# A change to a kernel

A Trainium2 kernel in raw Bass. Each change is traced through the code before it is run; then its result is given, and at the end why.

## The inputs

From the reference program:

~~~python
kernel_name = 'mk_adaln_d1_jaxref_r4_fb3e24'
~~~

The reference program's inputs, by name, type and shape:

~~~text
L0_attn_x: float32 [1, 2048, 512]
L0_attn_Wqkv_w: float32 [1536, 512]
L0_attn_Wqkv_b: float32 [1536]
L0_ffn_gate_w: float32 [32, 512]
L0_ffn_Wg: float32 [32, 512, 192]
L0_ffn_Wu: float32 [32, 512, 192]
L0_ffn_Wd: float32 [32, 192, 512]
L0_ffn_cWg: float32 [16, 512, 128]
L0_ffn_cWu: float32 [16, 512, 128]
L0_ffn_cWd: float32 [16, 128, 512]
L0_c: float32 [1, 512]
L0_wmod: float32 [512, 3072]
~~~

## The kernel

This version passes the check below. Parts that the changes do not touch are left out, as marked.

~~~python
from contextlib import ExitStack
import numpy as np
import concourse.bass as bass
from concourse import mybir
F32 = mybir.dt.float32
F32R = mybir.dt.float32r
F16 = mybir.dt.float16
I32 = mybir.dt.int32
U32 = mybir.dt.uint32
ALU = mybir.AluOpType
ACT = mybir.ActivationFunctionType
AX = mybir.AxisListType
P = 128
T, D = 2048, 512
H, DH = 16, 32
KT = D // P
# ... lines 17 to 21 left out
SWAP = [(i + DH // 2) % DH for i in range(DH)]
# ... lines 23 to 26 left out
def mod_columns(nc, out, wmod, silu_c, ms=range(KT)):
    for m in ms:
        for k in range(KT):
            last = nc.tensor.matmul(out[:, m:m + 1], wmod[:, k, m * P:(m + 1) * P], silu_c[:, k:k + 1],
                                    start=(k == 0), stop=(k == KT - 1))
    return last
def mod_row(nc, out, wmod, silu_cb):
    for k in range(KT):
        last = nc.tensor.matmul(out[:, :], silu_cb[:, k], wmod[:, k], start=(k == 0), stop=(k == KT - 1))
    return last
def gate_floor(nc, dve, out, gate, scratch, step, before):
    n = [before]
    def link(ins):
        n[0] += 1
        ins.then_inc(step, 1)
        dve.wait_ge(step, n[0])
# ... lines 43 to 48 left out
def modulation_and_projection(nc, d, keep):
    with ExitStack() as ctx:
        sb = lambda name, shape, dt=F32: ctx.enter_context(nc.sbuf_tensor(name, shape, dt))
        sem = lambda name: ctx.enter_context(nc.semaphore(name))
        pb = lambda name: ctx.enter_context(nc.psum_tensor(name, [P, CH], F32))
        wmod = sb("wmod_sb", [P, 3, KT, D])
# ... lines 55 to 77 left out
        ident, mod_col, gate_row, v_all, x_all, silu_c, silu_cb = (
            keep[n] for n in ("ident", "mod_col", "gate_row", "v_all", "x_all", "silu_c", "silu_cb"))
        s_small = sem("small_loaded")
        s_wmod = [sem(f"wmod{g}_loaded") for g in GROUPS_1]
# ... lines 82 to 88 left out
        s_mod = sem("mod_done")
# ... lines 90 to 107 left out
        s_store = [sem(f"parts{i}_stored") for i in range(2)]
# ... lines 109 to 111 left out
        def _(sp):
# ... lines 113 to 115 left out
            wm = d["wmod"].rearrange("(k p) (g n) -> g p k n", p=P, n=D)
            xs = d["x"].rearrange("(c t p) n -> c p t n", p=P, t=4)
            sp.dma_start(x_all[:, 0:4], xs[0]).then_inc(s_x0, 16)
            for g in GROUPS_1[:2]:
                sp.dma_start(wmod[:, g], wm[g]).then_inc(s_wmod[g], 16)
# ... lines 121 to 123 left out
            for r in range(4):
                sp.dma_start(cos_t[DH * r:DH * r + DH, :], d["cos"]).then_inc(s_tab, 16)
                sp.dma_start(sin_t[DH * r:DH * r + DH, :], d["sin"]).then_inc(s_tab, 16)
            for c in range(1, NCH):
                sp.dma_start(x_all[:, 4 * c:4 * c + 4], xs[c]).then_inc(s_x, 16)
            sp.dma_start(wmod[:, 2], wm[2]).then_inc(s_wmod[2], 16)
            with sp.Fori(0, NCH) as c:
                for j in range(JOBS):
                    s, o = divmod(j, KT)
                    rows = slice(o * P, (o + 1) * P)
                    sp.wait_ge(s_hi, c * JOBS + j + 1)
                    sp.dma_start(d["qk_parts"][0, s, rows, bass.ds(c * CH, CH)], part_hi[:, j % 2].bitcast(F32)).then_inc(s_store[j % 2], 16)
                    sp.wait_ge(s_lo, c * JOBS + j + 1)
                    sp.dma_start(d["qk_parts"][1, s, rows, bass.ds(c * CH, CH)], part_lo[:, j % 2].bitcast(F32)).then_inc(s_store[j % 2], 16)
# ... lines 138 to 140 left out
        def _(pool):
# ... lines 142 to 145 left out
            nc.gpsimd.memset(v_all[:, :, :, DH:DH + 1], 1.0).then_inc(s_const, 1)
            nc.gpsimd.memset(eps_col[:, :], EPS).then_inc(s_const, 1)
            pool.wait_ge(s_silu, 1)
            nc.gpsimd.tensor_copy(silu_cb[:, :, :], silu_c[:, :].unsqueeze(2).to_broadcast([P, KT, P])).then_inc(s_sb, 1)
            pool.wait_ge(s_tab, 16 * 8)
            with pool.Fori(0, NCH) as c:
                for j in range(JOBS):
# ... lines 153 to 155 left out
                    nc.gpsimd.tensor_tensor(by_cos[:, j % 2], biased[:, j % 2], cos_t[:, bass.ds(c * CH, CH)],
# ... lines 157 to 195 left out
        def _(dve):
            def ln(c, first):
                if not first:
                    dve.wait_ge(s_x, (NCH - 1) * 16)
                for t in range(4):
                    nc.vector.bn_stats(stats[:, t], x_all[:, bass.ds(c * 4 + t, 1)].rearrange("p o n -> p (o n)")).then_inc(s_st, 1)
# ... lines 202 to 208 left out
                for t in range(4):
                    last = nc.vector.tensor_scalar(x_n[:, t], x_all[:, bass.ds(c * 4 + t, 1)].rearrange("p o n -> p (o n)"), meanvar[:, t, 0:1], rstd[:, t:t + 1],
                                                   ALU.subtract, ALU.mult)
                    last.then_inc(s_xn, 1)
            def mod_part(i):
                dve.wait_ge(s_mod, i + 1)
                nc.vector.tensor_scalar(mod_col[:, i], pm[i][:, 0:KT], float(i), None,
                                        ALU.add).then_inc(s_modc, 1)
            def chunk(c, last):
                for j in range(JOBS):
# ... lines 219 to 224 left out
                    nc.vector.tensor_tensor(swapped[:, j % 2], swapped[:, j % 2], sin_t[:, bass.ds(c * CH, CH)],
# ... lines 226 to 240 left out
                for t in range(4):
                    dve.wait_ge(s_pj, c * 12 + JOBS + t + 1)
                    nc.vector.tensor_tensor(v_all[:, bass.ds(c * 4 + t, 1), :, 0:DH].rearrange("p o h w -> p (o h) w"),
                                            pj[t % 4][:, :].rearrange("p (h w) -> p h w", w=DH),
                                            b_v[:, :].rearrange("p (h w) -> p h w", w=DH), ALU.add).then_inc(s_v, 1)
# ... lines 246 to 255 left out
            dve.wait_ge(s_mod, 3)
            gate_floor(nc, dve, gate_row[:, 0], pm[0][:, :], floor_t, s_flo, 0)
        @block.tensor
        def _(pe):
# ... lines 260 to 268 left out
            def chunk(c, b, first, last):
                for j in range(JOBS + 4):
# ... lines 271 to 274 left out
                    elif not first:
# ... lines 276 to 291 left out
            for g in GROUPS_1[:2]:
                pe.wait_ge(s_wmod[g], 16)
                mod_columns(nc, pm[g], wmod[:, g], silu_c).then_inc(s_mod, 1)
# ... lines 295 to 302 left out
            mod_row(nc, pm[0], wmod[:, 2], silu_cb).then_inc(s_mod, 1)
PAIRS = H // 2
BLK = 2 * NCH
QK_ROWS = 3 * DH
MASK = -56576.0
def block_pairs():
    return [(h, c, kt) for h in range(2) for c in range(NCH) for kt in range(0, 4 * c + 4, 2)]
def first_query(c, kt):
    return 0 if c == 0 and kt == 1 else max(0, (kt - 4 * c) * P)
# ... lines 312 to 315 left out
SLOTS = block_pairs()
UNITS = max_units()
LAST_OF_CHUNK = [n for n, (i, c, _) in enumerate(UNITS) if i % 4 == 3 and c == i // 4]
# ... lines 319 to 324 left out
def max_items():
    out = []
    for n in range(len(UNITS)):
        out.append(("unit", n))
        out += [("rows", cq) for cq, last in enumerate(LAST_OF_CHUNK) if n == last + 3]
    return out + [("rows", NCH - 1)]
ITEMS = max_items()
N_I = len(ITEMS)
ROWS_ITEM = [ITEMS.index(("rows", cq)) for cq in range(NCH)]
def items_of(slot):
    last = [N_I - 1] if slot == N_S - 1 else []
    span = UNIT_TO - UNIT_FROM + 1
    return [y for y in range(N_I - 1) if UNIT_FROM + y * span // (N_I - 1) == slot] + last
def ended_chunk(slot):
    h, c, kt = SLOTS[slot]
    return NCH * h + c if kt == 4 * c + 2 else None
def attention(nc, d, keep):
    with ExitStack() as ctx:
        sb = lambda name, shape, dt=F32: ctx.enter_context(nc.sbuf_tensor(name, shape, dt))
        sem = lambda name: ctx.enter_context(nc.semaphore(name))
        pb = lambda name, shape: ctx.enter_context(nc.psum_tensor(name, shape, F32))
        ident, v_all, x_all, gate_row, mod_col, silu_c, silu_cb = (
            keep[n] for n in ("ident", "v_all", "x_all", "gate_row", "mod_col", "silu_c", "silu_cb"))
        rows = QK_ROWS + 2
        q_st = [[sb(f"q_st{b}{h}", [rows, T], F32R) for h in range(2)] for b in range(2)]
        k_st = [[sb(f"k_st{b}{h}", [rows, T], F32R) for h in range(2)] for b in range(2)]
        v_h = [sb(f"v_h{h}", [P, TT, DH + 1]) for h in range(2)]
        probs = sb("probs", [P, KEEP_P, CH])
        o_t = sb("o_t", [P, 2, CH])
        wmod = sb("wmod_late", [P, 3, KT, D])
        floor_t = sb("floor_t2", [P, 2, D])
        ident16 = sb("ident16", [P, P], F16)
        mask16 = sb("mask16", [P, P], F16)
        fold = sb("fold", [P, DH + 1])
        max_part = sb("max_part", [P, 2, TT, NCH])
        max_q = sb("max_q", [P, 2, 4])
        neg_hi = sb("neg_hi", [P, 2, 4], F32R)
        neg_cols = sb("neg_cols", [P, 2, 2, 4])
        neg_rows = sb("neg_rows", [16, 2, P], F32R)
        rden = sb("rden", [P, 4])
        out_h = sb("out_h", [P, 4, DH])
        s_bank = pb("s_bank", [P, 2, CH])
        m_bank = pb("m_bank", [P, 2, 2, CH])
# ... lines 368 to 373 stand in the diff
        s_red = sem("max_reduced")
        s_mq = sem("max_of_chunk_done")
        s_nh = sem("neg_hi_done")
        s_nc = sem("neg_cols_done")
        s_mrow = [sem(f"neg_rows{c}_placed") for c in range(NCH)]
        s_s = sem("scores_done")
        s_exp = sem("exp_done")
        s_mask = sem("probs_masked")
        s_pv = sem("pv_done")
        s_oe = sem("o_t_copied")
        s_comb = sem("o_folded")
        s_rd = sem("denominator_done")
        s_norm = sem("normalized")
        s_og = sem("output_gated")
        s_x2 = sem("x_added")
        s_wmod = sem("wmod_late_loaded")
        s_mod = sem("mod_done2")
        s_modc = sem("mod_copied2")
        s_flo = sem("gate_floor2")
        block = ctx.enter_context(nc.Block())
        MASKED = [n for n, (h, c, kt) in enumerate(SLOTS) if kt >= 4 * c]
# ... lines 395 to 406 stand in the diff
                    for part in range(2):
                        r = h * 8 + part * 4
                        sp.dma_start(q_st[b][h][QK_ROWS + part:QK_ROWS + part + 1, cq * CH:(cq + 1) * CH].bitcast(F32),
                                     neg_rows[r:r + 4, cq % 2, :].bitcast(F32)).then_inc(s_mrow[cq], 16)
            def step(it, s, more):
                st = 2 * it + s
                place_max(st + 1, 1 - s, 0)
                place_max(st + 1, 1 - s, 1)
                if more:
                    sp.wait_ge(s_s, st * N_BLK + N_BLK // 2)
                    load(st + 2, s, 0)
                place_max(st + 1, 1 - s, 2)
                place_max(st + 1, 1 - s, 3)
# ... lines 420 to 428 stand in the diff
                place_max(0, 0, cq)
            with sp.Fori(0, PAIRS // 2 - 1) as it:
                for s in range(2):
                    step(it, s, True)
            step(PAIRS // 2 - 1, 0, False)
            for c in range(NCH):
                sp.wait_ge(s_mrow[c], PAIRS * 64)
        @block.gpsimd
        def _(pool):
            def copy_v(head, h):
                nc.gpsimd.tensor_copy(v_h[h][:, :, :], v_all[:, :, bass.ds(head, 1), :].rearrange("p t o w -> p t (o w)")
                                      ).then_inc(s_vh, 1)
            nc.gpsimd.memset(ident16[:, :], 0.0).then_inc(s_cst, 1)
            nc.gpsimd.memset(mask16[:, :], 0.0).then_inc(s_cst, 1)
            nc.gpsimd.memset(fold[:, :], 0.0).then_inc(s_cst, 1)
            pool.wait_ge(s_cst, 3)
            nc.gpsimd.affine_select(out=ident16[:, :], in_=ident16[:, :], compare_op=ALU.not_equal, fill=1.0,
                                    base=0, pattern=[[-1, P]], channel_multiplier=1).then_inc(s_cst, 1)
            nc.gpsimd.affine_select(out=mask16[:, :], in_=mask16[:, :], compare_op=ALU.is_ge, fill=MASK,
                                    base=0, pattern=[[-1, P]], channel_multiplier=1).then_inc(s_cst, 1)
            nc.gpsimd.affine_select(out=fold[:, :], in_=fold[:, :], compare_op=ALU.not_equal, fill=1.0,
                                    base=0, pattern=[[-1, DH + 1]], channel_multiplier=1).then_inc(s_cst, 1)
            pool.wait_ge(s_cst, 6)
            nc.gpsimd.affine_select(out=fold[:, :], in_=fold[:, :], compare_op=ALU.not_equal, fill=1.0,
                                    base=-P // 2, pattern=[[-1, DH + 1]], channel_multiplier=1).then_inc(s_cst, 1)
            pool.wait_ge(s_cst, 7)
            for h in range(2):
                copy_v(h, h)
            def step(st, first, last):
                for n in MASKED:
                    h, c, kt = SLOTS[n]
                    for j in range(2):
                        blk = 2 * n + j
                        wait_apart(pool, s_exp, st * N_BLK + blk + 1, s_cst)
                        q0 = first_query(c, kt + j)
                        w = (kt + j - 4 * c) * P + P - q0
                        tile = probs[:, blk % KEEP_P, q0:q0 + w]
                        nc.gpsimd.affine_select(out=tile, in_=tile, compare_op=ALU.is_ge, fill=0.0,
                                                base=P - w, pattern=[[1, w]], channel_multiplier=-1).then_inc(s_mask, 1)
                    if c == 0 and kt == 2:
                        if h == 0 and not first:
                            wait_apart(pool, s_pv, st * N_BLK, s_cst)
                            copy_v(2 * st + 1, 1)
                        if h == 1 and not last:
                            wait_apart(pool, s_pv, st * N_BLK + N_BLK // 2, s_cst)
                            copy_v(2 * st + 2, 0)
            step(0, True, False)
            with pool.Fori(0, PAIRS // 2 - 1) as it:
                for s in range(2):
                    step(2 * it + 1 + s, False, False)
            step(PAIRS - 1, False, True)
        @block.scalar
        def _(act):
            def copy_o(st, k, first):
                act.wait_ge(s_pv, st * N_BLK + pv_until(k))
                if not (first and k < 2):
                    act.wait_ge(s_comb, 8 * st + k - 1)
                nc.scalar.activation(o_t[:, k % 2], o_bank[:, k % 2], ACT.Copy).then_inc(s_oe, 1)
            def step(st, first, last):
                for n in range(N_S):
                    h, c, kt = SLOTS[n]
                    for j in range(2):
                        blk = 2 * n + j
                        act.wait_ge(s_s, st * N_BLK + blk + 1)
                        if not (first and blk < KEEP_P):
                            act.wait_ge(s_pv, st * N_BLK + blk - KEEP_P + 1)
                        q0 = first_query(c, kt + j)
                        nc.scalar.activation(probs[:, blk % KEEP_P, q0:], s_bank[:, blk % 2, q0:], ACT.Exp,
                                             scale=DH ** -0.5).then_inc(s_exp, 1)
                    if n >= PV_LAG and ended_chunk(n - PV_LAG) is not None:
                        copy_o(st, ended_chunk(n - PV_LAG), first)
                    if n == PV_LAG - 1 and not first:
                        copy_o(st - 1, 2 * NCH - 1, False)
                if last:
                    copy_o(st, 2 * NCH - 1, first)
            act.wait_ge(s_zero, 1)
            step(0, True, False)
            with act.Fori(0, PAIRS // 2 - 1) as it:
                for s in range(2):
                    step(2 * it + 1 + s, False, False)
            step(PAIRS - 1, False, True)
        @block.vector
        def _(dve):
            def reduce_unit(pair, y, u):
                i, c, w = UNITS[u]
                dve.wait_ge(s_max, pair * N_I + y + 1)
                nc.vector.tensor_reduce(max_part[:, :, i, c], m_bank[:, y % 2, :, 0:w], AX.X, ALU.max).then_inc(s_red, 1)
            def max_of_chunk(pair, cq):
                m = pair * NCH + cq
                dve.wait_ge(s_red, pair * N_I + ITEMS.index(("unit", LAST_OF_CHUNK[cq])) + 1)
# ... lines 519 to 526 left out
            def copy_rows(pair, y, cq, first):
                dve.wait_ge(s_max, pair * N_I + y + 1)
                if cq >= 2:
                    dve.wait_ge(s_mrow[cq - 2], (pair + 1) * 64)
                elif not first:
                    dve.wait_ge(s_mrow[cq + 2], pair * 64)
                nc.vector.tensor_copy(neg_rows[:, cq % 2], m_bank[0:16, y % 2, 0, 0:P]).then_inc(s_red, 1)
            def item(pair, y, first):
                what, arg = ITEMS[y]
                if what == "rows":
                    copy_rows(pair, y, arg, first)
# ... lines 538 to 541 left out
            def normalize(st, k, head):
                h, c = divmod(k, 4)
                dve.wait_ge(s_comb, 8 * st + k + 1)
                o = o_bank[:, k % 2, 0:4 * (DH + 1)].rearrange("p (i w) -> p i w", i=4)
                nc.vector.reciprocal(rden[:, :], o[:, :, DH]).then_inc(s_rd, 1)
                dve.wait_ge(s_rd, 8 * st + k + 1)
                nc.vector.tensor_tensor(out_h[:, :, :], o[:, :, 0:DH], rden[:, :].unsqueeze(2).to_broadcast([P, 4, DH]),
                                        ALU.mult).then_inc(s_norm, 1)
                dve.wait_ge(s_norm, 8 * st + k + 1)
                cols = bass.ds(head * DH, DH)
                nc.vector.tensor_tensor(out_h[:, :, :], out_h[:, :, :], gate_row[:, 0:1, cols].to_broadcast([P, 4, DH]),
# ... lines 553 to 557 left out
            nc.vector.memset(o_bank[:, :, :], 0.0).then_inc(s_zero, 1)
            for b in range(2):
                for h in range(2):
                    nc.vector.memset(k_st[b][h][QK_ROWS:QK_ROWS + 2, :].bitcast(F32), 1.0).then_inc(s_zero, 1)
            for y in range(N_I):
                item(0, y, True)
            for i in range(2):
                dve.wait_ge(s_mod, i + 1)
                nc.vector.tensor_scalar(mod_col[:, 2 + i], s_bank[:, i, 0:KT], float(i), None, ALU.add).then_inc(s_modc, 1)
            dve.wait_ge(s_mod, 3)
            gate_floor(nc, dve, gate_row[:, 1], o_bank[:, 1], floor_t, s_flo, 0)
            def step(st, first, last):
                for what, arg in timeline(first, last):
                    if what == "item":
                        item(st + 1, arg, False)
                    elif what == "fold":
                        normalize(st, arg, 2 * st + arg // NCH)
                    elif what == "fold before":
                        normalize(st - 1, arg, 2 * st - 2 + arg // NCH)
            step(0, True, False)
            with dve.Fori(0, PAIRS // 2 - 1) as it:
                for s in range(2):
                    step(2 * it + 1 + s, False, False)
            step(PAIRS - 1, False, True)
        @block.tensor
        def _(pe):
            def unit(pair, b, y, u):
# ... lines 585 to 587 left out
                for h in range(2):
                    r = slice(h * DH, (h + 1) * DH)
                    last = nc.tensor.matmul(m_bank[:, y % 2, h, 0:w], q_st[b][h][r, i * P:(i + 1) * P],
                                            k_st[b][h][r, c * CH:c * CH + w], start=True, stop=True)
# ... lines 592 to 596 left out
            def item(pair, b, y, first):
                if not (first and y < 2):
                    pe.wait_ge(s_red, pair * N_I + y - 1)
# ... lines 600 to 606 left out
            def scores(st, s, n, first):
                h, c, kt = SLOTS[n]
                for j in range(2):
                    blk = 2 * n + j
                    if not (first and blk < 2):
                        pe.wait_ge(s_exp, st * N_BLK + blk - 1)
                    q0 = first_query(c, kt + j)
                    nc.tensor.matmul(s_bank[:, blk % 2, q0:], k_st[s][h][:, (kt + j) * P:(kt + j + 1) * P],
                                     q_st[s][h][:, c * CH + q0:(c + 1) * CH], start=True, stop=True).then_inc(s_s, 1)
            def pv(st, n, first):
                h, c, kt = SLOTS[n]
                k = NCH * h + c
                masked = len([m for m in MASKED if m <= n])
                if kt >= 4 * c:
                    pe.wait_ge(s_mask, st * 2 * len(MASKED) + 2 * masked)
                else:
                    pe.wait_ge(s_exp, st * N_BLK + 2 * n + 2)
                if kt == 0:
                    if c == 0:
                        pe.wait_ge(s_vh, 2 * st + h + 1)
                    if not (first and k < 2):
                        pe.wait_ge(s_norm, 8 * st + k - 1)
                    elif k == 1:
                        pe.wait_ge(s_flo, 6)
                for j in range(2):
                    q0 = first_query(c, kt + j)
                    last = nc.tensor.matmul(o_bank[64 * j:64 * j + DH + 1, k % 2, q0:], v_h[h][:, kt + j, :],
                                            probs[:, (2 * n + j) % KEEP_P, q0:], start=(kt == 0), stop=(kt == 4 * c + 2))
                    last.then_inc(s_pv, 1)
            def fold_o(st, k):
                pe.wait_ge(s_oe, 8 * st + k + 1)
                for i in range(4):
                    last = nc.tensor.matmul(o_bank[:, k % 2, i * (DH + 1):(i + 1) * (DH + 1)], o_t[:, k % 2, i * P:(i + 1) * P],
                                            fold[:, :], start=True, stop=True)
                last.then_inc(s_comb, 1)
# ... lines 642 to 650 stand in the diff
                    pe.wait_ge(s_wmod, 48)
# ... lines 652 to 665 stand in the diff
                    elif what == "pv before":
                        pv(st - 1, arg, False)
# ... lines 668 to 684 stand in the diff
        if n < N_S:
            out.append(("scores", n))
        if not last:
            out += [("item", y) for y in items_of(n)]
        if n < FOLD_LAG:
            k = ended_chunk(n - FOLD_LAG)
            if not first and k is not None:
                out.append(("fold before", k))
        elif ended_chunk(n - FOLD_LAG) is not None:
            out.append(("fold", ended_chunk(n - FOLD_LAG)))
        if n < PV_LAG:
            if not first:
                out.append(("pv before", N_S + n - PV_LAG))
        elif n - PV_LAG < N_S:
            out.append(("pv", n - PV_LAG))
    return out
E_N, TOP = 32, 4
SLOT_TILE = 320
SUBS = [(0, P), (P, P), (2 * P, SLOT_TILE - 2 * P)]
REGION = -(-T // SLOT_TILE) * SLOT_TILE
N_MORE = REGION // SLOT_TILE - 1
CHUNKS = E_N // 2
# ... lines 707 to 711 left out
I_REST = I_BIG - P
# ... lines 713 to 716 left out
    sem = lambda name: ctx.enter_context(nc.semaphore(name))
# ... lines 718 to 726 left out
def load_expert(eng, d, keep, e, b):
    eng.dma_start(keep["w_gu"][b][:, :, :], d["w_gu"][bass.ds(e, 1)].rearrange("o (k p) n -> p (o k) n", p=P)
                  ).then_inc(keep["w_gu_loaded"][b], 16)
    w_d, loaded = keep["w_d"][b], keep["w_d_loaded"][b]
    eng.dma_start(w_d[:, 0, :], d["w_d"][bass.ds(e, 1), 0:P].rearrange("o p n -> p (o n)")).then_inc(loaded, 16)
    for rows in (slice(0, I_REST), slice(I_REST, 2 * I_REST)):
        eng.dma_start(w_d[rows, 1, :], d["w_d"][bass.ds(e, 1), P:I_BIG].rearrange("o p n -> p (o n)")).then_inc(loaded, 16)
def load_chunk(eng, d, keep, c):
    eng.dma_start(keep["c_gu"][:, :, :], d["w_gu_s"][bass.ds(c, 1)].rearrange("o (k p) n -> p (o k) n", p=P)
                  ).then_inc(keep["chunk_loaded"], 16)
    eng.dma_start(keep["c_d"][:, :], d["w_d_s"][bass.ds(c, 1)].rearrange("o p n -> p (o n)")
                  ).then_inc(keep["chunk_loaded"], 16)
def route(nc, d, keep):
    with ExitStack() as ctx:
        sb = lambda name, shape, dt=F32: ctx.enter_context(nc.sbuf_tensor(name, shape, dt))
        sem = lambda name: ctx.enter_context(nc.semaphore(name))
# ... lines 743 to 750 left out
        eps_col = sb("eps_col2", [P, 1])
# ... lines 752 to 770 left out
        before = sb("before", [P, P], F16)
# ... lines 772 to 793 left out
        s_gw = sem("gate_w_loaded")
        s_cst = sem("constants_set3")
        s_cst2 = sem("constants_set4")
# ... lines 797 to 799 left out
        s_mv = sem("meanvar_done2")
        s_std = sem("std_done2")
# ... lines 802 to 821 left out
        def _(sp):
            sp.dma_start(gate_w[:, :, :], d["gate_t"].rearrange("(k p) e -> p k e", p=P)).then_inc(s_gw, 16)
# ... lines 824 to 827 left out
            sp.wait_ge(s_cst, 5)
# ... lines 829 to 848 left out
        def _(pool):
            nc.gpsimd.iota(blank[:, :], [[0, 5], [1, P]], base=ROWS, channel_multiplier=0).then_inc(s_cst, 1)
            nc.gpsimd.memset(zero_rows[:, :], 0.0).then_inc(s_cst, 1)
            nc.gpsimd.memset(ones_h[:, :], 1.0).then_inc(s_cst, 1)
            nc.gpsimd.memset(eps_col[:, :], EPS).then_inc(s_cst, 1)
            nc.gpsimd.memset(ones_f[:, :], 1.0).then_inc(s_cst, 1)
            pool.wait_ge(s_cst, 5)
            nc.gpsimd.affine_select(out=before[:, :], in_=ones_h[:, :], compare_op=ALU.is_gt, fill=0.0,
                                    base=0, pattern=[[1, P]], channel_multiplier=-1).then_inc(s_cst2, 1)
            nc.gpsimd.iota(expert_no[:, :], [[1, E_N]], base=0, channel_multiplier=0,
                           allow_small_or_imprecise_dtypes=True).then_inc(s_cst2, 1)
            nc.gpsimd.iota(region_of[:, :], [[REGION, E_N]], base=0, channel_multiplier=0,
                           allow_small_or_imprecise_dtypes=True).then_inc(s_cst2, 1)
            nc.gpsimd.iota(row_no[:, :, :], [[1, TOP], [TOP * P, TT]], base=0, channel_multiplier=TOP).then_inc(s_cst2, 1)
            nc.gpsimd.iota(start_v[:, :, :], [[SLOT_TILE, N_MORE], [2 * REGION, CHUNKS]], base=SLOT_TILE,
                           channel_multiplier=0, allow_small_or_imprecise_dtypes=True).then_inc(s_cst2, 1)
            nc.gpsimd.iota(number_1[:, :], [[0, 1]], base=1, channel_multiplier=1,
                           allow_small_or_imprecise_dtypes=True).then_inc(s_cst2, 1)
            nc.gpsimd.iota(first_i[:, 0:1], [[0, 1]], base=0, channel_multiplier=1).then_inc(s_cst2, 1)
            nc.gpsimd.iota(first_i[:, 1:2], [[0, 1]], base=0, channel_multiplier=2 * REGION).then_inc(s_cst2, 1)
            pool.wait_ge(s_blank, 16)
            for c in range(NCH):
                b = c % 2
                pool.wait_ge(s_slot, c + 1)
                for t in range(4):
                    for k in range(TOP):
                        nc.gpsimd.indirect_dma_start(
                            out=d["slots"], out_offset=bass.IndirectOffsetOnAxis(ap=slot_i[:, c, k, t:t + 1], axis=0),
                            in_=row_no[:, k, 4 * c + t:4 * c + t + 1], in_offset=None).then_inc(s_scat, 16)
            pool.wait_ge(s_scat, 16 * TOP * TT)
        @block.scalar
        def _(act):
            def modulate(c, b):
                act.wait_ge(s_mv, c + 1)
                nc.scalar.activation(std[:, :], meanvar[:, :, 1], ACT.Sqrt, bias=eps_col[:, :]).then_inc(s_std, 1)
                for k in range(KT):
                    act.wait_ge(s_tp, c * KT + k + 1)
                    nc.scalar.activation(h_t[:, b, k], tp[k % 2][:, :], ACT.Identity, bias=mod_col[:, 2, k:k + 1],
                                         scale=mod_col[:, 3, k:k + 1]).then_inc(s_ht, 1)
            modulate(0, 0)
            for c in range(NCH):
                if c + 1 < NCH:
                    modulate(c + 1, (c + 1) % 2)
                act.wait_ge(s_d, c * 2 + 1)
                nc.scalar.activation(top_exp[:, :, :], top_logit[:, :, :], ACT.Exp).then_inc(s_e, 1)
        @block.vector
        def _(dve):
            spread_e = lambda ap: ap.unsqueeze(1).to_broadcast([P, 4, E_N])
            def normalize(c, b):
                for t in range(4):
                    nc.vector.bn_stats(stats[:, t], x_all[:, c * 4 + t]
                                       ).then_inc(s_st, 1)
                dve.wait_ge(s_st, c * 4 + 4)
                for t in range(4):
                    last = nc.vector.bn_aggr(meanvar[:, t], stats[:, t])
                last.then_inc(s_mv, 1)
                dve.wait_ge(s_std, c + 1)
                nc.vector.reciprocal(rstd[:, :], std[:, :]).then_inc(s_rs, 1)
                dve.wait_ge(s_rs, c + 1)
                for t in range(4):
                    nc.vector.tensor_scalar(x_n[:, b, t], x_all[:, c * 4 + t],
                                            meanvar[:, t, 0:1], rstd[:, t:t + 1],
                                            ALU.subtract, ALU.mult).then_inc(s_xn, 1)
            def choose(c, b):
                steps = [0]
                def link(ins, wait=True):
                    steps[0] += 1
                    ins.then_inc(chain, 1)
                    if wait:
# ... lines 918 to 923 stand in the diff
                    link(nc.vector.max(top_v[:, t], capped[:, t]), t == 3)
                for t in range(4):
                    link(nc.vector.max_index(top_i[:, t], top_v[:, t], capped[:, t]), t == 3)
                link(nc.vector.tensor_copy(top_f[:, :, :], top_i[:, :, :]))
                link(nc.vector.tensor_tensor(onehot[:, :, :, :],
                                             top_f[:, :, 0:TOP].rearrange("p t k -> p k t").unsqueeze(3).to_broadcast([P, TOP, 4, E_N]),
                                             expert_no[:, :].unsqueeze(1).unsqueeze(1).to_broadcast([P, TOP, 4, E_N]),
                                             ALU.is_equal))
                with nc.allow_low_precision("ones and zeros"):
                    nc.vector.tensor_reduce(mask_h[:, :, :], onehot[:, :, :, :].rearrange("p k t e -> p t e k"),
                                            AX.X, ALU.add).then_inc(s_mask, 1)
                link(nc.vector.tensor_reduce(row_max[:, :], logits[:, :, :], AX.X, ALU.max), False)
                link(nc.vector.tensor_tensor(picked[:, :, :, :], onehot[:, :, :, :], spread_k(logits[:, :, :]), ALU.mult))
                link(nc.vector.tensor_reduce(top_logit[:, :, :], picked[:, :, :, :], AX.X, ALU.add))
                nc.vector.tensor_tensor(top_logit[:, :, :], top_logit[:, :, :],
                                        row_max[:, :].unsqueeze(1).to_broadcast([P, TOP, 4]), ALU.subtract
                                        ).then_inc(s_d, 1)
                dve.wait_ge(s_d, 2 * c + 1)
                dve.wait_ge(s_pos, c + 1)
                link(nc.vector.tensor_tensor(slot_f[:, :, :], pos[:, b], spread_e(region_of[:, :]), ALU.add))
                link(nc.vector.tensor_tensor(picked[:, :, :, :], onehot[:, :, :, :], spread_k(slot_f[:, :, :]), ALU.mult))
                link(nc.vector.tensor_reduce(slot_k[:, :, :], picked[:, :, :, :], AX.X, ALU.add))
                nc.vector.tensor_copy(slot_i[:, c], slot_k[:, :, :]).then_inc(s_slot, 1)
                with nc.allow_low_precision("whole numbers up to the number of tiles"):
                    link(nc.vector.tensor_reduce(count_c[:, :], mask_h[:, :, :].rearrange("p t e -> p e t"), AX.X, ALU.add))
                nc.vector.tensor_tensor(count_h[:, :], count_h[:, :], count_c[:, :], ALU.add).then_inc(s_d, 1)
                dve.wait_ge(s_d, 2 * c + 2)
                dve.wait_ge(s_e, c + 1)
                link(nc.vector.tensor_reduce(top_sum[:, :], top_exp[:, :, :].rearrange("p k t -> p t k"), AX.X, ALU.add))
                link(nc.vector.reciprocal(top_rec[:, :], top_sum[:, :]))
                link(nc.vector.tensor_tensor(weights[:, :, 4 * c:4 * c + 4], top_exp[:, :, :],
                                             top_rec[:, :].unsqueeze(1).to_broadcast([P, TOP, 4]), ALU.mult))
                assert steps[0] == LINKS
            LINKS = 22
# ... lines 958 to 965 stand in the diff
                    if c >= 1:
                        dve.wait_ge(s_xns[(c + 1) % 2], 16 * ((c + 1) // 2))
                    normalize(c + 1, (c + 1) % 2)
                choose(c, c % 2)
            last = [NCH * LINKS]
            def link(ins):
                last[0] += 1
                ins.then_inc(chain, 1)
                dve.wait_ge(chain, last[0])
            dve.wait_ge(s_tot, 1)
            link(nc.vector.tensor_reduce(chunk_max[:, :], tot.rearrange("p (c two) -> p c two", two=2), AX.X, ALU.max))
            for r in range(N_MORE):
                link(nc.vector.tensor_scalar(flags[:, r], chunk_max[:, :], float((r + 1) * SLOT_TILE), None, ALU.is_gt))
            flat = flags[:, :, :].rearrange("p r c -> p (r c)")
            link(nc.vector.tensor_tensor_scan(flag_sum[:, :], ones_f[:, :], flat, 0.0, ALU.mult, ALU.add))
            link(nc.vector.tensor_scalar(chosen[:, :], flag_sum[:, :], number_1[:, 0:1], None, ALU.is_equal))
            link(nc.vector.tensor_tensor(chosen[:, :], chosen[:, :], flat, ALU.mult))
            link(nc.vector.tensor_tensor(prod[:, :], chosen[:, :], start_v[:, :, :].rearrange("p r c -> p (r c)"), ALU.mult))
            link(nc.vector.tensor_reduce(more_f[:, 1:2], prod[:, :], AX.X, ALU.add))
            link(nc.vector.tensor_tensor(flags[:, :, :], chosen[:, :].rearrange("p (r c) -> p r c", c=CHUNKS),
                                         expert_no[:, 0:CHUNKS].unsqueeze(1).to_broadcast([P, N_MORE, CHUNKS]), ALU.mult))
            link(nc.vector.tensor_reduce(more_f[:, 0:1], flags[:, :, :], AX.XY, ALU.add))
            nc.vector.tensor_copy(more_i[:, :], more_f[:, :]).then_inc(s_list, 1)
            nc.vector.tensor_scalar(n_pairs[:, 0:1], flag_sum[:, N_MORE * CHUNKS - 1:], float(CHUNKS), None,
                                    ALU.add).then_inc(s_list, 1)
            dve.wait_ge(s_list, 2)
        @block.tensor
        def _(pe):
            pe.wait_ge(s_gw, 16)
# ... lines 995 to 1000 stand in the diff
                    for t in range(4):
                        last = nc.tensor.transpose(tp[k % 2][:, t * P:(t + 1) * P], x_n[:, b, t, k * P:(k + 1) * P],
                                                   ident[:, :])
                    last.then_inc(s_tp, 1)
                pe.wait_ge(s_ht, (c + 1) * KT)
                for t in range(4):
                    for k in range(KT):
                        last = nc.tensor.matmul(lg[b][:, t], h_t[:, b, k, t * P:(t + 1) * P], gate_w[:, k],
                                                start=(k == 0), stop=(k == KT - 1))
                last.then_inc(s_lg, 1)
            route_logits(0, 0)
            for c in range(NCH):
                b = c % 2
                pe.wait_ge(s_mask, c + 1)
                nc.tensor.matmul(pos[:, b], before[:, :], mask_h[:, :, :], start=True, stop=False)
                for t in range(3):
                    nc.tensor.matmul(pos[:, b, t + 1:4], ones_h[:, :], mask_h[:, t:t + 1].to_broadcast([P, 3 - t, E_N]),
                                     start=False, stop=False)
                if c:
                    pe.wait_ge(s_d, 2 * c)
                nc.tensor.matmul(pos[:, b], ones_h[:, :], count_h[:, :].unsqueeze(1).to_broadcast([P, 4, E_N]),
                                 start=False, stop=True).then_inc(s_pos, 1)
# ... lines 1023 to 1028 left out
def experts(nc, d, keep):
    with ExitStack() as ctx:
        sb = lambda name, shape, dt=F32: ctx.enter_context(nc.sbuf_tensor(name, shape, dt))
        sem = lambda name: ctx.enter_context(nc.semaphore(name))
# ... lines 1033 to 1076 left out
        def _(sp):
            def entry(it, what, top):
                return sp.value_load(tile_list[0:1, bass.ds(it * 2 + what, 1)], min_val=0, max_val=top)
            def pair_of(it):
                return (entry(it, 0, CHUNKS - 1), entry(it, 1, (E_N - 2) * REGION + REGION - SLOT_TILE))
            def load_rows(pair, b, to, loaded):
# ... lines 1083 to 1085 left out
                sp.dma_start(to[b][:, 0:n], d["slots"][bass.ds(s, n * P), :].rearrange("(p j) o -> p (j o)", p=P)
                             ).then_inc(loaded[b], 16)
                sp.dma_start(to[b][0:SLOT_TILE - n * P, n:n + 1], d["slots"][bass.ds(s + n * P, SLOT_TILE - n * P), :]
                             ).then_inc(loaded[b], 16)
# ... lines 1090 to 1121 left out
        def _(pool):
            def gather(g, b):
                wait_apart(pool, s_tok, g + 1, one)
                for j, (s0, n) in enumerate(SUBS):
                    nc.gpsimd.indirect_dma_start(
                        out=x_g[b][0:n, j, :], out_offset=None, in_=d["x_norm"],
                        in_offset=bass.IndirectOffsetOnAxis(ap=toks_i[b][0:n, j:j + 1], axis=0)).then_inc(s_xg[b], 16)
# ... lines 1129 to 1131 left out
            with pool.Fori(0, n) as it:
                for b in range(2):
                    g = it * 2 + b
                    gather(g + 1, 1 - b)
                    for j, (s0, m) in enumerate(SUBS):
                        wait_apart(pool, s_yc, g * 3 + j + 1, one)
                        nc.gpsimd.indirect_dma_start(
                            out=d["y_rows"], out_offset=bass.IndirectOffsetOnAxis(ap=rows_i[b][0:m, j:j + 1], axis=0),
                            in_=y_sb[b][0:m, j, :], in_offset=None).then_inc(s_ys[b], 16)
        @block.scalar
        def _(act):
# ... lines 1143 to 1154 left out
            def x_high(g, half):
                for odd in range(2):
                    act.wait_ge(s_xt[odd], g * 2 + half + 1)
                ks = slice(2 * half, 2 * half + 2)
                nc.scalar.activation(x_p[:, 0, ks], x_t[:, ks], ACT.Copy).then_inc(s_xh, 1)
            def gate(g, j):
                act.wait_ge(s_gu, g * 5 + (1, 3, 4)[j])
                rows = slice(0, I_REST) if j == 1 else slice(0, P)
                nc.scalar.activation(gated[rows, j], gu[(0, 2, 3)[j]][rows, 0:SLOT_TILE], ACT.Silu).then_inc(s_silu, 1)
            def act_high(g, j):
                rows = slice(0, I_REST) if j == 1 else slice(0, P)
                act.wait_ge(s_act, g * 3 + j + 1)
                nc.scalar.activation(a_p[rows, j, 0], act_t[rows, j], ACT.Copy).then_inc(s_ah, 1)
# ... lines 1168 to 1173 left out
            with act.Fori(0, n) as it:
                for b in range(2):
# ... lines 1176 to 1191 left out
                    for i, (s0, m) in enumerate(SUBS):
# ... lines 1193 to 1199 left out
        def _(dve):
            def low(part, whole, high, done):
                nc.vector.tensor_tensor(part, whole, high, ALU.subtract).then_inc(done, 1)
# ... lines 1203 to 1214 left out
            def x_low(g, half):
                dve.wait_ge(s_xh, g * 2 + half + 1)
                ks = slice(2 * half, 2 * half + 2)
                low(x_p[:, 1, ks], x_t[:, ks], x_p[:, 0, ks], s_xl)
            def tokens(pair, b):
                dve.wait_ge(s_rg[b], pair * 32 + 32)
                for j, (s0, n) in enumerate(SUBS):
# ... lines 1222 to 1232 left out
            with dve.Fori(0, n) as it:
                for b in range(2):
                    g = it * 2 + b
                    weights_low(g + 1, 1 - b)
                    for j in range(3):
                        rows = slice(0, I_REST) if j == 1 else slice(0, P)
# ... lines 1239 to 1243 left out
                        else:
                            up = gu[1][:, 0:SLOT_TILE] if j == 0 else gu[2][I_REST:P, 0:SLOT_TILE]
                            nc.vector.tensor_tensor(act_t[rows, j], gated[rows, j], up, ALU.mult).then_inc(s_act, 1)
# ... lines 1247 to 1249 left out
                        if j == 1:
                            low(a_p[I_REST:P, 1, 0], act_t[rows, 1], a_p[rows, 1, 0], s_al)
# ... lines 1252 to 1264 left out
        def _(pe):
            def transpose_x(g, b, k):
                if k >= 2:
                    pe.wait_ge(s_xt[k % 2], g * 2 + 1)
                for j, (s0, n) in enumerate(SUBS):
# ... lines 1270 to 1276 left out
            with pe.Fori(0, n) as it:
                for b in range(2):
# ... lines 1279 to 1281 left out
                    for j, (which, c0, cols) in enumerate(JOBS_GU):
# ... lines 1283 to 1296 left out
                    for i, (s0, m) in enumerate(SUBS):
                        rows = slice(s0, s0 + m)
                        for j in range(3):
# ... lines 1300 to 1306 left out
                            if j == 1:
                                nc.tensor.matmul(yb[i][0:m, :], a_p[:, 1, 0, rows], w[:, 0], start=False, stop=False)
                                nc.tensor.matmul(yb[i][0:m, :], a_p[0:I_REST, 1, 0, rows], w[0:I_REST, 1],
                                                 start=False, stop=False)
                            else:
                                for ap, wp in THREE:
                                    last = nc.tensor.matmul(yb[i][0:m, :], a_p[:, j, ap, rows], w[:, wp],
# ... lines 1314 to 1319 left out
        sem = lambda name: ctx.enter_context(nc.semaphore(name))
# ... lines 1321 to 1377 left out
def adaln_moe_kernel(nc, d):
# ... lines 1379 to 1385 left out
    with ExitStack() as ctx:
        sb = lambda name, shape, dt=F32: ctx.enter_context(nc.sbuf_tensor(name, shape, dt))
        keep = {
# ... lines 1389 to 1392 left out
            "silu_cb": sb("silu_cb", [P, KT, P]),
# ... lines 1394 to 1398 left out
        with ExitStack() as early:
            v_all = early.enter_context(nc.sbuf_tensor("v_all", [P, TT, H, DH + 1], F32))
# ... lines 1401 to 1407 left out
def rotary_tables():
    inv = (np.float32(1.0) / np.float32(10000.0) ** (np.arange(0, DH, 2, dtype=np.float32) / np.float32(DH)))
# ... lines 1410 to 1412 left out
def kernel(**inputs):
# ... lines 1414 to 1419 left out
    arrays = {
# ... lines 1421 to 1424 left out
        "wmod": a["L0_wmod"],
# ... lines 1426 to 1441 left out
~~~

## The check

Each version is built for the chip and then run in the instruction-level simulator with its race detector on. The run must end, and the outputs must be finite and agree with the reference within bounds. A version can fail by a data race, a semaphore race, a deadlock, NaN or inf, wrong values, a read of memory that it has not written, or a refusal by the build. The simulator fills memory that was never written with NaN and refuses most reads of bytes that still belong to an earlier tile.

## Change 1, to the kernel above

~~~diff
--- before.py
+++ after.py
@@ -368,6 +368,7 @@
         o_bank = pb("o_bank", [P, 2, CH])
         s_cst = sem("constants_set2")
         s_zero = sem("o_bank_zeroed")
+        s_lead = [[sem(f"stack{b}{h}_leading_loaded") for h in range(2)] for b in range(2)]
         s_ld = [[sem(f"stack{b}{h}_loaded") for h in range(2)] for b in range(2)]
         s_vh = sem("v_head_copied")
         s_max = sem("max_scores_done")
@@ -395,12 +396,16 @@
         @block.sync
         def _(sp):
             parts = d["qk_parts"]
-            def load(pair, b, h):
+            def load(pair, b, h, leading=(True, False)):
                 order = [(0, 0), (0, 1), (1, 0)] if h == 0 else [(0, 1), (0, 0), (1, 0)]
-                for r, (qp, kp) in enumerate(order):
-                    src = bass.ds((pair * 2 + h) * DH, DH)
-                    sp.dma_start(q_st[b][h][r * DH:(r + 1) * DH, :].bitcast(F32), parts[qp, 0, src, :]).then_inc(s_ld[b][h], 16)
-                    sp.dma_start(k_st[b][h][r * DH:(r + 1) * DH, :].bitcast(F32), parts[kp, 1, src, :]).then_inc(s_ld[b][h], 16)
+                src = bass.ds((pair * 2 + h) * DH, DH)
+                for lead in leading:
+                    for r, (qp, kp) in enumerate(order):
+                        if ((qp, kp) == (0, 0)) == lead:
+                            done = (s_lead if lead else s_ld)[b][h]
+                            rows = slice(r * DH, (r + 1) * DH)
+                            sp.dma_start(q_st[b][h][rows, :].bitcast(F32), parts[qp, 0, src, :]).then_inc(done, 16)
+                            sp.dma_start(k_st[b][h][rows, :].bitcast(F32), parts[kp, 1, src, :]).then_inc(done, 16)
             def place_max(pair, b, cq):
                 sp.wait_ge(s_red, pair * N_I + ROWS_ITEM[cq] + 1)
                 for h in range(2):
@@ -420,9 +425,11 @@
                 if more:
                     sp.wait_ge(s_s, st * N_BLK + N_BLK)
                     load(st + 2, s, 1)
-            for b in range(2):
+            for leading in ((True,), (False,)):
                 for h in range(2):
-                    load(b, b, h)
+                    load(0, 0, h, leading)
+            for h in range(2):
+                load(1, 1, h)
             for i, g in enumerate(GROUPS_2):
                 sp.dma_start(wmod[:, i], d["wmod"].rearrange("(k p) (g n) -> g p k n", p=P, n=D)[g]).then_inc(s_wmod, 16)
             for cq in range(NCH):
@@ -642,9 +649,11 @@
             pe.wait_ge(s_cst, 7)
             pe.wait_ge(s_zero, 5)
             for h in range(2):
-                pe.wait_ge(s_ld[0][h], 96)
+                pe.wait_ge(s_lead[0][h], 32)
             late = [(i, m) for i in range(2) for m in range(KT)]
             for y in range(N_I):
+                if y == N_I - 1:
+                    mod_row(nc, o_bank[:, 1], wmod[:, 2], silu_cb).then_inc(s_mod, 1)
                 item(0, 0, y, True)
                 if y >= N_I // 2 and y % 2 == 0 and late:
                     i, m = late.pop(0)
@@ -652,14 +661,15 @@
                     last = mod_columns(nc, s_bank[:, i], wmod[:, i], silu_c, [m])
                     if m == KT - 1:
                         last.then_inc(s_mod, 1)
-            mod_row(nc, o_bank[:, 1], wmod[:, 2], silu_cb).then_inc(s_mod, 1)
             pe.wait_ge(s_modc, 2)
-            def step(st, s, first, last, loaded):
+            def step(st, s, first, last, loaded, loaded_next):
                 for what, arg in timeline(first, last):
                     if what == "scores":
                         h, c, kt = SLOTS[arg]
                         if h == 0 and kt == 0:
                             pe.wait_ge(s_mrow[c], (st + 1) * 64)
+                        if c == 0 and kt == 0:
+                            pe.wait_ge(s_ld[s][h], loaded * 64)
                         scores(st, s, arg, first)
                     elif what == "pv":
                         pv(st, arg, first)
@@ -668,17 +678,17 @@
                     elif what == "item":
                         if arg == 0:
                             for h in range(2):
-                                pe.wait_ge(s_ld[1 - s][h], loaded * 96)
+                                pe.wait_ge(s_lead[1 - s][h], loaded_next * 32)
                         item(st + 1, 1 - s, arg, False)
                     elif what == "fold":
                         fold_o(st, arg)
                     elif what == "fold before":
                         fold_o(st - 1, arg)
-            step(0, 0, True, False, 1)
+            step(0, 0, True, False, 1, 1)
             with pe.Fori(0, PAIRS // 2 - 1) as it:
-                step(2 * it + 1, 1, False, False, it + 2)
-                step(2 * it + 2, 0, False, False, it + 2)
-            step(PAIRS - 1, 1, False, True, None)
+                step(2 * it + 1, 1, False, False, it + 1, it + 2)
+                step(2 * it + 2, 0, False, False, it + 2, it + 2)
+            step(PAIRS - 1, 1, False, True, PAIRS // 2, None)
 def timeline(first, last):
     out = []
     for n in range(N_S + FOLD_LAG if last else N_S):
@@ -918,6 +928,8 @@
                         dve.wait_ge(chain, c * LINKS + steps[0])
                 spread_k = lambda ap: ap.unsqueeze(1).to_broadcast([P, TOP, 4, E_N])
                 dve.wait_ge(s_lg, c + 1)
+                if c == 0:
+                    dve.wait_ge(s_cst2, 8)
                 link(nc.vector.tensor_copy(logits[:, :, :], lg[b][:, :, :]), False)
                 link(nc.vector.tensor_scalar(capped[:, :, :], lg[b][:, :, :], SATURATED, None, ALU.min))
                 for t in range(4):
@@ -958,8 +970,6 @@
             with nc.allow_low_precision("a count of zero"):
                 nc.vector.memset(count_h[:, :], 0.0).then_inc(s_zc, 1)
             dve.wait_ge(s_zc, 1)
-            dve.wait_ge(s_gw, 16)
-            dve.wait_ge(s_cst2, 8)
             normalize(0, 0)
             for c in range(NCH):
                 if c + 1 < NCH:
@@ -995,6 +1005,8 @@
             pe.wait_ge(s_cst2, 8)
             def route_logits(c, b):
                 pe.wait_ge(s_xn, c * 4 + 4)
+                if c == 0:
+                    pe.wait_ge(s_cst2, 8)
                 for k in range(KT):
                     if k >= 2:
                         pe.wait_ge(s_ht, c * KT + k - 1)
~~~

### Trace

1. The hunks in order.
- Semaphores: `s_lead[b][h]` is added, four in all.
- SP `load`: the q/k row groups split into a leading pair (`(qp, kp) == (0, 0)`, signals `s_lead`) and the rest (signals `s_ld`).
- SP start: leading loads of pair 0, then its rest, then pair 1 whole.
- PE start: waits `s_lead[0][h] >= 32`; `mod_row` into `o_bank[:, 1]` moves before the last item.
- PE `step`: new `s_ld` wait at each head's first scores; the item wait becomes `s_lead`; the arguments are `loaded`, `loaded_next`.
- Route, DVE: `s_gw` and `s_cst2` waits before `normalize(0, 0)` are removed; an `s_cst2` wait is added in `choose` for c == 0.
- Route, PE: an `s_cst2` wait is added in `route_logits` for c == 0.

2. Do the leading rows match what the max matmuls read? They read `q_st[b][h][r, ...]` and `k_st[b][h][r, ...]` with `r = slice(h * DH, (h + 1) * DH)`. For h = 0, `(0, 0)` is at r = 0, rows 0 to 31. For h = 1 the order is `[(0, 1), (0, 0), (1, 0)]`, so `(0, 0)` is at r = 1, rows 32 to 63. Both match. One leading load is two DMAs, 32 counts; the rest is four, 64 counts. `rows` inside `load` is local and leaves the outer `rows` alone.

3. Do the counts follow the pairs? `step(0, 0, True, False, 1, 1)` wants 64 on buffer 0 (pair 0) and 32 on buffer 1 (pair 1). For it = 0, step 1 wants `s_ld[1] >= 64` (pair 1) and `s_lead[0] >= 64` (pair 2, second load); step 2 wants `s_ld[0] >= 128` and `s_lead[1] >= 64` (pair 3). For it = 2, step 5 wants `s_ld[1] >= 192` (pairs 1, 3, 5) and `s_lead[0] >= 128` (pairs 0, 2, 4, 6); step 6 wants 256 and 128. Step 7 has `loaded = 4`, so 256 for pairs 1, 3, 5, 7; its `None` is never multiplied, since `timeline` emits items only when `not last`. All agree.

4. Can a later load's increments meet an earlier wait? The next load into buffer s, head 0 follows `sp.wait_ge(s_s, st * N_BLK + N_BLK // 2)`, and those scores come behind PE's `s_ld[s][0]` wait. Its `s_lead` wait came a step earlier on PE. Head 1 reloads after `st * N_BLK + N_BLK`, behind its own wait. Each wait takes the full total of its loads, as the Trainium skill's DMA page requires. Scores contract the leading rows too, and PE already waited for them before the items of that pair. No mixed increments remain.

5. Could the new wait deadlock? Pair st + 1 is loaded by SP in step st - 1 on `s_s` thresholds met within that step's scores. Pair 0 and pair 1 loads are issued at the start with no wait. Each needed load precedes the PE wait that consumes it, so there is no cycle here.

6. `mod_row` early: are its weights and bank ready? `late` holds eight entries, popped at even y from `N_I // 2`, each behind `pe.wait_ge(s_wmod, 48)`. The body of `max_units` is left out; the causal set of 40 units would give `N_I = 44`, pops at 22, 24, ..., 36, all before y = 43. Then `s_mod` still rises 1, 2, 3 in order. The bank `o_bank[:, 1]` was cleared by DVE, and PE holds `s_zero >= 5`. DVE reads it after `dve.wait_ge(s_mod, 3)`; the first `pv` into it, k == 1, waits `s_flo >= 6`. The maxima go to other banks. This move holds.

7. Route, the removed block. `dve.wait_ge(s_gw, 16)` and `dve.wait_ge(s_cst2, 8)` stood before `normalize(0, 0)`. What did they cover directly? DVE reads `expert_no`, `region_of`, `ones_f`, `number_1` and `start_v`, all at or after `choose(0)`, where the new `s_cst2` wait stands before `logits`. `gate_w` is read only by PE, which keeps `pe.wait_ge(s_gw, 16)`. PE also keeps `pe.wait_ge(s_cst2, 8)`, so its added wait is redundant.

8. What did they cover through others? `normalize(0, 0)` raises `s_mv`, and ACT's first instruction follows that:
`act.wait_ge(s_mv, c + 1)` then `nc.scalar.activation(std[:, :], meanvar[:, :, 1], ACT.Sqrt, bias=eps_col[:, :])`.
`eps_col` ("eps_col2", allocated in this phase) is written by Pool: `nc.gpsimd.memset(eps_col[:, :], EPS).then_inc(s_cst, 1)`, the fourth of five `s_cst` instructions. Before the change the order was: memset, `pool.wait_ge(s_cst, 5)`, eight `s_cst2` increments, DVE's `s_cst2 >= 8`, `bn_stats`, `s_mv`, ACT. That ordered the memset before the Sqrt.

9. Does another line still order them? The ACT block is printed whole: `modulate(0, 0)` is its first call, and its only wait before the Sqrt is `s_mv >= 1`. DVE before that signal has now `count_h` memset, `dve.wait_ge(s_zc, 1)`, four `bn_stats`, `dve.wait_ge(s_st, 4)`, four `bn_aggr`. The `s_zc` increment is on DVE's own memset. None of these waits on Pool. The new `s_cst2` wait in `choose(0)` is reached after `s_lg`, which needs `h_t` from ACT, far behind the Sqrt. PE's waits come after as well: ACT's Sqrt precedes `s_tp`. So Pool's write and ACT's read of `eps_col` have no path between them.

10. How would it show? Engines run independently and synchronise only by semaphores, as the Trainium skill's architecture page states. Pool does an iota of 640 elements, two memsets, then `eps_col`; DVE does four 512-element `bn_stats` meanwhile. The memset may well land first in time, giving right values, yet the pair is unordered on every schedule. If it landed late, the read would take unwritten or stale bytes. Later Sqrts (c >= 1) are ordered: `modulate(1, 1)` needs `normalize(1)`, which stands before `choose(0)`, so even c = 1 lacks the DVE wait, but it has another route: `s_tp` from PE, which waited `s_cst2 >= 8`. Only c = 0 is open.

11. Forecast. The attention hunks close on counts and order. The removed DVE wait also carried the ordering of `eps_col` to ACT, and nothing replaces it before the first Sqrt. With the race detector on, a data race on `eps_col` between Pool's memset and ACT's bias read is expected; an unwritten read is only a schedule-dependent alternative and ranks second.

Verdict before the run: it fails with a data race (chance of passing: 5 in 100).

### Result

The version failed with a data race.

~~~text
RaceCondition: Single-core race (core 0)
READ(eps_col2) without proper synchronization with prior op WRITE(eps_col2) which is Pool instruction #329, but this READ is only synchronized with Pool instructions through #325.
Prior Instruction I-8003 :  PL Memset out=[dt.float32@eps_col2_set:[[1, 128], [1, 1]]] mode=Const constant=925353388  update:S[constants_set3]++1
Current Instruction I-8215 : ACT Activation wait:S[meanvar_done2]>=1 out=[dt.float32@std2_set:[[4, 128], [1, 4]]] in=[dt.float32@meanvar2_set+1:[[8, 128], [2, 4]], dt.float32@eps_col2_set:[[1, 128], [1, 1]], 1, 0] func=ActivationFunctionType.Sqrt  update:S[std_done2]++1
~~~

## Trying a fix

Steps 8 and 9 found this fault: I-8003 is Pool's memset of `eps_col2`, instruction #329, and I-8215 is ACT's Sqrt, ordered only through #325 by `s_mv >= 1`. ACT needs its own `s_cst >= 5` wait; restoring DVE's wait would undo the early start.

~~~diff
--- before.py
+++ after.py
@@ -896,4 +896,5 @@
                     nc.scalar.activation(h_t[:, b, k], tp[k % 2][:, :], ACT.Identity, bias=mod_col[:, 2, k:k + 1],
                                          scale=mod_col[:, 3, k:k + 1]).then_inc(s_ht, 1)
+            act.wait_ge(s_cst, 5)
             modulate(0, 0)
             for c in range(NCH):
~~~

Five is the whole printed count of `s_cst`, and the eps memset is its fourth increment, so the wait orders it before every Sqrt, later chunks included. Pool raises the count without waiting for ACT, so no cycle arises, and SP already waits for the same value. DVE keeps its early `normalize(0, 0)`, and its other constants stand behind the wait in `choose`. The remaining risk is a second unordered access among left-out lines. Chance of passing: 91 in 100.

The patched version passed the check.

The run confirms that `act.wait_ge(s_cst, 5)` closes the reported race and that no second one shows in the simulator; the patched version was not run on a chip. The patch cures the fault. It holds back ACT's first Sqrt and, through `s_std`, what follows it; DVE's `bn_stats` and `bn_aggr` of `normalize(0, 0)` still start early. The try's words "ordered only through #325 by `s_mv >= 1`" credit the wrong signal: the memset is the fourth Pool instruction of the phase and has number 329, so by that count #325 stands before the phase, and `s_mv` orders none of the phase's Pool instructions before the Sqrt. PE's `s_cst2` wait inside `route_logits` remains redundant. The attention hunks were not tested alone.

## Why change 1 failed

The deciding rule is the Trainium skill's on its architecture page: engines run in parallel and synchronize only through semaphores. Before the change, DVE's `s_cst2` wait ahead of `normalize(0, 0)` protected ACT's bias read, because Pool raises `s_cst2` only after its own `pool.wait_ge(s_cst, 5)`. A chip is exposed as well: the Sqrt could read old bytes as its bias if the memset is late. How often that happens is not run.

The trace in hindsight. The forecast was right, and by the real cause. Steps 8 and 9 decided it, and their conclusion holds. Step 9's clause "PE's waits come after as well" is wrong for one of the waits: PE's first `pe.wait_ge(s_cst2, 8)` stands near the head of its block and waits on nothing from ACT; what comes after the Sqrt is `s_tp`, the signal by which that wait could reach ACT.

Recounted: eight `s_cst2` increments are printed, the memset is the fourth of five on `s_cst`, and the leading and remaining loads give 32 and 64 per head.

Step 6 rests on left-out lines for "`N_I = 44`", since `max_units` is not printed. Step 10's relative timing of Pool and DVE is a guess that the message does not test. The patched version keeps the moved `mod_row`, the `s_lead` split and the wait in `choose`, so the simulator accepts the parts of the change that steps 2 to 7 judge, taken together; it settles nothing about the chip.

To carry over. When a wait is removed or moved later on one engine, list the operands of other engines that were ordered only through the signals which that engine gives after the old wait, such as a bias tile written by Pool and read by ACT behind a DVE semaphore.
